# A change to a kernel

A Trainium2 kernel in raw Bass. Each change is traced through the code before it is run; then its result is given, and at the end why.

## The inputs

The reference program's inputs, by name, type and shape:

~~~text
L0_attn_hidden_states: float32 [8, 256, 256]
L0_attn_w_qkv: float32 [256, 768]
L0_attn_b_qkv: float32 [768]
L0_attn_w_proj: float32 [256, 256]
L0_attn_b_proj: float32 [256]
L0_ffn_router_w: float32 [256, 64]
L0_ffn_router_bias: float32 [64]
L0_ffn_wg: float32 [64, 256, 64]
L0_ffn_wu: float32 [64, 256, 64]
L0_ffn_wd: float32 [64, 64, 256]
L0_ffn_swg: float32 [2, 256, 256]
L0_ffn_swu: float32 [2, 256, 256]
L0_ffn_swd: float32 [2, 256, 256]
L1_attn_W_in: float32 [9248, 256]
L1_attn_conv_w: float32 [512, 1, 4]
L1_attn_conv_b: float32 [512]
L1_attn_A_log: float32 [32]
L1_attn_D_param: float32 [512]
L1_attn_dt_bias: float32 [32]
L1_attn_W_out: float32 [256, 512]
L1_ffn_W0: float32 [1024, 256]
L1_ffn_bias0: float32 [1024]
L1_ffn_W1: float32 [256, 1024]
L1_ffn_bias1: float32 [256]
~~~

## The kernel

This version passes the check below. Parts that the changes do not touch are left out, as marked.

~~~python
from contextlib import ExitStack
import concourse.bass as bass
from concourse import mybir
F32 = mybir.dt.float32
F32R = mybir.dt.float32r
BF16 = mybir.dt.bfloat16
F16 = mybir.dt.float16
ALU = mybir.AluOpType
ACT = mybir.ActivationFunctionType
AX = mybir.AxisListType
P = 128
D = 256
KD = D // P
B, S = 8, 256
NT = B * S // P
TOK = B * S
EPS = 1e-5
NH, HD = 16, 16
NE, FE, TOPK = 64, 64, 4
ROUTED = NE * FE // P
SHARED = 4
# ... lines 22 to 36 left out
        self.bank, self.held, self.kept = 0, [[], []], 0
    def next_stage(self):
        self.bank = 1 - self.bank
# ... lines 40 to 84 left out
VW = 2 * HD
FRONT = NT // NCH
FSEQS = FRONT // 2
def stage_front(chip, x, xh, xl, ident, blank, vpad, qk_dram, stack, consts, ins):
    nc = chip.nc
    chip.next_stage()
    NB = 2 * KD
    STEPS = NCH * NB
    PARTBUFS = 3
    with ExitStack() as ctx:
# ... lines 95 to 98 left out
        negmean, var, rstd, shift = (sb(n, [P, NT]) for n in ("negmean", "var", "rstd", "shift"))
# ... lines 100 to 130 left out
        with nc.Block() as block:
            @block.sync
            def _(sp):
# ... lines 134 to 141 left out
                for name in ("identb", "causal_add", "reach", "bproj", "wproj"):
                    sp.dma_start(consts[name][:], ins[name]).then_inc(consts["loaded"], 16)
                for n in range(STEPS):
                    c, blk = n // NB, n % NB
                    sp.wait_ge(qk_parts, n + 1)
                    side, k = blk // KD, blk % KD
                    for run in RUNS:
                        r, z, at = run[side]
                        sp.dma_start(qk_dram[side, k, r:z, :, c * CHUNK:(c + 1) * CHUNK]
# ... lines 151 to 157 left out
                for m in range(STEPS - PARTBUFS, STEPS):
                    sp.wait_ge(qk_stored[m % PARTBUFS], stored_until(m))
            @block.gpsimd
            def _(pool):
                chip.clear_old()
                link = linker(pool, pool_link)
                def deviations(g):
                    pool.wait_ge(var_ready, g + 1)
                    link(nc.gpsimd.tensor_tensor(rstd[:, tiles(g)], var[:, tiles(g)], power[:, tiles(g)], ALU.pow))
                    nc.gpsimd.tensor_tensor(shift[:, tiles(g)], negmean[:, tiles(g)], rstd[:, tiles(g)],
                                            ALU.mult).then_inc(rstd_ready, 1)
                def gaps(c):
                    pairs = vpad[:, tiles(c), :].rearrange("p t (a z) -> p t a z", z=2 * VW)
                    nc.gpsimd.memset(pairs[:, :, :, HD:HD + VW], 0.0).then_inc(gaps_set, 1)
# ... lines 172 to 188 left out
            def _(pe):
# ... lines 190 to 199 left out
                def project(n):
                    c, blk = n // NB, n % NB
                    if n >= 3:
                        pe.wait_ge(qk_whole, n - 2)
                    if blk == 0:
                        pe.wait_ge(lo_ready, (c + 1) * FSEQS)
                    terms = [(w, a, k) for k in range(KD) for w, a in ((wh, xh), (wh, xl), (wl, xh))]
                    for m, (w, a, k) in enumerate(terms):
                        last = nc.tensor.matmul(pq[n % 3][:], w[:, k, blk * P:(blk + 1) * P],
                                                a[:, k, c * CHUNK:(c + 1) * CHUNK],
                                                start=(m == 0), stop=(m == len(terms) - 1))
                    last.then_inc(qk_done, 1)
                def values(t):
                    if t >= 2:
                        pe.wait_ge(v_out, t - 1)
                    terms = [(a, w, k) for k in range(KD) for a, w in ((xh, wh), (xh, wl), (xl, wh))]
                    for m, (a, w, k) in enumerate(terms):
                        last = nc.tensor.matmul(pv[t % 2][:], a[:, k, t * P:(t + 1) * P], w[:, k, 2 * D:],
                                                start=(m == 0), stop=(m == len(terms) - 1))
                    last.then_inc(v_done, 1)
# ... lines 220 to 222 left out
                for c in range(NCH):
                    for blk in range(NB):
                        if blk == NB - 1 and c + 1 < NCH:
                            turn(c + 1)
                        project(c * NB + blk)
                        values(c * NB + blk)
            @block.scalar
            def _(act):
                def normal(g):
                    act.wait_ge(rstd_ready, g + 1)
                    for b in range(g * FSEQS, (g + 1) * FSEQS):
                        if b >= 2:
                            act.wait_ge(xn_turned, b - 1)
                        for i in range(2):
                            t = 2 * b + i
                            last = nc.scalar.activation(xn[:, b % 2, i, :], x[:, t, :], ACT.Identity,
                                                        bias=shift[:, t:t + 1], scale=rstd[:, t:t + 1])
                        last.then_inc(xn_ready, 1)
                def high_part(g):
                    for b in range(g * FSEQS, (g + 1) * FSEQS):
                        act.wait_ge(xn_turned, b + 1)
                        nc.scalar.activation(xh[:, :, b * S:(b + 1) * S], turned[b % 2][:],
                                             ACT.Copy).then_inc(hi_ready, 1)
                def take(n):
# ... lines 247 to 252 left out
                    form = dict(bias=bqk_s[:, blk:blk + 1], scale=1.0 / HD if blk < KD else 1.0)
# ... lines 254 to 265 left out
                            high_part(c + 1)
            @block.vector
            def _(dve):
                link = linker(dve, chain)
                def statistics(g):
                    dve.wait_ge(x_in[g], 16)
                    for t in range(g * FRONT, (g + 1) * FRONT):
                        last = nc.vector.bn_stats(stats[:, t, :], x[:, t, :])
                    link(last)
                    even_mean, even_m2 = stats[:, tiles(g), 1], stats[:, tiles(g), 2]
                    odd_mean, odd_m2 = stats[:, tiles(g), 4], stats[:, tiles(g), 5]
                    both, diff, m2, sq, total = (small[:, i, tiles(g)] for i in range(5))
                    nc.vector.tensor_tensor(both, even_mean, odd_mean, ALU.add)
                    nc.vector.tensor_tensor(m2, even_m2, odd_m2, ALU.add)
                    link(nc.vector.tensor_tensor(diff, even_mean, odd_mean, ALU.subtract))
                    nc.vector.tensor_scalar(negmean[:, tiles(g)], both, -0.5, None, ALU.mult)
                    link(nc.vector.tensor_tensor(sq, diff, diff, ALU.mult))
                    link(nc.vector.scalar_tensor_tensor(total, sq, D / 4.0, m2, ALU.mult, ALU.add))
                    nc.vector.tensor_scalar(var[:, tiles(g)], total, 1.0 / D, EPS, ALU.mult,
                                            ALU.add).then_inc(var_ready, 1)
                def low_parts(g):
                    for b in range(g * FSEQS, (g + 1) * FSEQS):
                        dve.wait_ge(hi_ready, b + 1)
                        nc.vector.tensor_tensor(xl[:, :, b * S:(b + 1) * S], turned[b % 2][:],
                                                xh[:, :, b * S:(b + 1) * S].bitcast(F32),
                                                ALU.subtract).then_inc(lo_ready, 1)
                def split(n):
                    high, mid, _ = (parts[:, n % PARTBUFS, m, :] for m in split_order(n))
                    dve.wait_ge(qk_whole, n + 1)
                    if n >= 2:
                        dve.wait_ge(qk_parts, n - 1)
                    nc.vector.tensor_tensor(rest[:, n % 2, :], whole[:, n % 2, :], high, ALU.subtract
                                            ).then_inc(qk_rest, 1)
                    dve.wait_ge(qk_rest, n + 1)
                    nc.vector.tensor_copy(mid, rest[:, n % 2, :]).then_inc(qk_mid, 1)
                def keep(t):
                    dve.wait_ge(v_done, t + 1)
                    if t % TPC == 0:
                        dve.wait_ge(gaps_set, t // TPC + 1)
                    pairs = vpad[:, t, :].rearrange("p (a z) -> p a z", z=2 * VW)
                    def heads(ap, odd):
                        return ap.rearrange("p (a z) -> p a z", z=2 * HD)[:, :, odd * HD:(odd + 1) * HD]
                    for odd in range(2):
                        at = odd * (VW + HD)
                        last = nc.vector.tensor_tensor(pairs[:, :, at:at + HD], heads(pv[t % 2][:], odd),
                                                       heads(bv[:], odd), ALU.add)
                    last.then_inc(v_out, 1)
                statistics(0)
                dve.wait_ge(raw_loaded, 16)
                nc.vector.tensor_copy(flat(wh[:]), flat(wraw[:])).then_inc(split_done, 1)
                dve.wait_ge(split_done, 1)
                nc.vector.tensor_tensor(flat(wl[:]), flat(wraw[:]), flat(wh[:]).bitcast(F32),
                                        ALU.subtract).then_inc(split_done, 1)
                low_parts(0)
                dve.wait_ge(loaded, 32)
                nc.vector.tensor_scalar(bqk_s[:, 0:KD], bqk[:, 0:KD], 1.0 / HD, None, ALU.mult)
                nc.vector.tensor_copy(bqk_s[:, KD:], bqk[:, KD:]).then_inc(bias_ready, 1)
                statistics(1)
                for c in range(NCH):
                    for blk in range(NB):
                        n = c * NB + blk
                        split(n)
                        if blk == 2 and c + 1 < NCH:
                            low_parts(c + 1)
                        keep(n)
                        if blk == 0 and c + 2 < NCH:
                            statistics(c + 2)
HALF = NH // 2
UNITS = 2 * B
QUADS = 4
HEADS = [2 * g + odd for odd in range(2) for g in range(QUADS)]
# ... lines 337 to 345 stand in the diff
        src = qk_dram[side, k, :, :, seq * S:(seq + 1) * S]
        sp.dma_start(stack[0:ALIBI, u % ROOM, side, :, :],
                     src.rearrange("r (c j) l -> (r c) j l", c=HD)).then_inc(in_loaded[u % ROOM], 16)
FILL_FIRST, FILL_AT = 7, 4
def stage_attention(chip, vpad, qk_dram, stack, consts, y, ident, fill, ins):
    nc = chip.nc
    chip.next_stage()
    STEPS = UNITS * HALF
    LOADS = 2
    with ExitStack() as ctx:
        sb, pb = chip.memory(ctx)
        wproj, bproj, identb, mask, reach = (consts[n] for n in ("wproj", "bproj", "identb", "causal_add", "reach"))
        ones = sb("ones", [P, 2, VW])
        masked = sb("masked", [P, 2, 3 * P])
        highest = sb("highest", [P, 2, HALF, 2])
        shift = sb("shift", [2 * HALF, P])
        short = sb("short", [2 * HALF, PARTS, P], BF16)
        left = sb("left", [2 * HALF, P])
        probT = sb("probT", [P, HELD, 3 * P])
        rinv = sb("rinv", [P, S])
        oT = sb("oT", [P, 2, KD, S])
        ps = [pb(f"ps{n}", [P, 512]) for n in range(S_BANKS)]
# ... lines 368 to 373 stand in the diff
        scored, maxed = chip.sem("scored"), chip.sem("maxed")
        max_turned, shift_out = chip.sem("max_turned"), chip.sem("shift_out")
        split_link, max_split = chip.sem("split_link"), chip.sem("max_split")
        turned, exped, pv_done = chip.sem("turned"), chip.sem("exped"), chip.sem("pv_done")
        inverted, normed = chip.sem("inverted"), chip.sem("normed")
        projected, y_ready = chip.sem("projected"), chip.sem("y_ready")
        def head(n):
            return n // HALF, HEADS[n % HALF]
        with nc.Block() as block:
            @block.sync
            def _(sp):
                def load(u):
                    if u >= ROOM:
                        sp.wait_ge(turned, (u - ROOM + 1) * HALF)
                    load_stack(sp, qk_dram, stack, in_loaded, u)
                def place(u):
                    sp.wait_ge(max_split, u + 1)
                    for part in range(PARTS):
                        row = stack[SHIFT + part:SHIFT + part + 1, u % ROOM, 0, :, :]
                        sp.dma_start(row.rearrange("p j (t l) -> p (j t) l", l=P),
                                     short[:, part, :]).then_inc(shift_loaded[u % 2], 16)
                for u in range(LEAD):
                    place(u)
                for u in range(UNITS):
                    if u + FIRST_UNITS < UNITS:
                        load(u + FIRST_UNITS)
                    if FILL_AT <= u < FILL_AT + FILL_FIRST:
                        fill(sp, u - FILL_AT)
                    if u + LEAD < UNITS:
                        place(u + LEAD)
            @block.gpsimd
            def _(pool):
                chip.clear_old()
                nc.gpsimd.memset(ones[:], 0.0).then_inc(ones_set, 1)
                pool.wait_ge(ones_set, 1)
                for odd in range(2):
                    last = nc.gpsimd.memset(ones[:, odd, odd * HD:(odd + 1) * HD], 1.0)
                last.then_inc(ones_set, 1)
                link = linker(pool, split_link)
                for u in range(UNITS):
                    pool.wait_ge(shift_out, u + 1)
                    if u:
                        pool.wait_ge(shift_loaded[(u - 1) % 2], ((u - 1) // 2 + 1) * PARTS * 16)
                    link(nc.gpsimd.tensor_copy(short[:, 0, :], shift[:]))
                    link(nc.gpsimd.tensor_tensor(left[:], shift[:], short[:, 0, :], ALU.subtract))
                    link(nc.gpsimd.tensor_copy(short[:, 1, :], left[:]))
                    nc.gpsimd.tensor_tensor(short[:, 2, :], left[:], short[:, 1, :], ALU.subtract
                                            ).then_inc(max_split, 1)
            @block.tensor
            def _(pe):
                pe.wait_ge(loaded, 6 * 16)
                pe.wait_ge(ones_set, 2)
                def scores(n):
                    u, h = head(n)
                    if n % HALF == 0:
                        pe.wait_ge(in_loaded[u % ROOM], (u // ROOM + 1) * LOADS * 16)
                    if n >= S_BANKS:
                        pe.wait_ge(maxed, n - S_BANKS + 1)
                    q, k = (stack[0:SHIFT, u % ROOM, side, h, :] for side in range(2))
                    dst = ps[n % S_BANKS]
                    nc.tensor.matmul(dst[:, 0:P], q[:, 0:P], k[:, 0:P], start=True, stop=True)
                    nc.tensor.matmul(dst[:, P:3 * P], q[:, P:S], k, start=True, stop=True,
                                     skip_group_check=True).then_inc(scored, 1)
                def scores_turned(n):
                    u, h = head(n)
                    if n % HALF == 0:
                        pe.wait_ge(shift_loaded[u % 2], (u // 2 + 1) * PARTS * 16)
                    if n >= T_BANKS:
                        pe.wait_ge(exped, n - T_BANKS + 1)
                    q, k = (stack[:, u % ROOM, side, h, :] for side in range(2))
                    dst = pst[n % T_BANKS]
                    nc.tensor.matmul(dst[:, 0:S], k[:, 0:P], q, start=True, stop=False, skip_group_check=True)
                    nc.tensor.matmul(dst[:, 0:P], identb[:], mask[:], start=False, stop=True,
                                     skip_group_check=True)
                    nc.tensor.matmul(dst[:, S:3 * P], k[:, P:S], q[:, P:S], start=True, stop=False,
# ... lines 449 to 490 stand in the diff
                    if 0 <= i < STEPS:
# ... lines 492 to 508 stand in the diff
                        act.wait_ge(pv_done, n // QUADS - 1)
                    nc.scalar.activation(probT[:, n % HELD, :], pst[n % T_BANKS][:, 0:3 * P], ACT.Exp
                                         ).then_inc(exped, 1)
                for i in range(-LEAD * HALF, STEPS):
                    n = i + LEAD * HALF
                    if i >= 0:
                        weigh(i)
                    if n % HALF == AT_TURN and 0 < n <= STEPS:
                        hand_over(n // HALF - 1)
            @block.vector
            def _(dve):
                def maxima(n):
                    u, j = n // HALF, HEADS[n % HALF]
                    dve.wait_ge(scored, n + 1)
                    if n % HALF == 0 and u >= 2:
                        dve.wait_ge(max_turned, u - 1)
                    form = dict(scale=1.0, scalar=-BIG, op0=ALU.add, op1=ALU.max)
                    src, dst = ps[n % S_BANKS], masked[:, n % 2, :]
                    if n >= 2:
                        dve.wait_ge(maxed, n - 1)
                    nc.vector.tensor_tensor_reduce(dst[:, 0:P], src[:, 0:P], reach[:, P:2 * P],
                                                   accum_out=highest[:, u % 2, j, 0:1], **form)
                    nc.vector.tensor_tensor_reduce(dst[:, P:3 * P], src[:, P:3 * P], reach[:],
                                                   accum_out=highest[:, u % 2, j, 1:2], **form).then_inc(maxed, 1)
                def invert(u, half):
                    if half == 0:
                        dve.wait_ge(pv_done, 2 * u + 2)
                        if u:
                            dve.wait_ge(normed, u)
                    cols = slice(half * P, (half + 1) * P)
                    nc.vector.reciprocal(rinv[:, cols], po[u % 2][:, 1, cols]).then_inc(inverted, 1)
                def normalise(u):
                    dve.wait_ge(inverted, 2 * u + 2)
                    nc.vector.tensor_tensor(oT[:, u // 2 % 2, u % 2, :], po[u % 2][:, 0, :], rinv[:],
                                            ALU.mult).then_inc(normed, 1)
                def add(seq):
                    dve.wait_ge(projected, seq + 1)
                    nc.vector.tensor_tensor(y[:, 2 * seq:2 * seq + 2, :], misc[:].rearrange("p (t n) -> p t n", n=D),
# ... lines 547 to 562 stand in the diff
BLANK = 8
BLANKS = SLOT_TILES // BLANK
QUAD = 4
NQ = SLOT_TILES // QUAD
COPIES = 3 * QUAD
DEEP = 3
WEXP = D + P
U32 = mybir.dt.uint32
I32 = mybir.dt.int32
def stage_moe(chip, x, y, ident, xs, xs_clear, fill, ys, t, ins):
    with ExitStack() as room:
        sb, _ = chip.memory(room)
        xh, xl = (sb(name, [P, KD, TOK], F32R) for name in ("xh", "xl"))
        rows = sb("rows", [P, NT, D])
        stage_route(chip, x, rows, xh, xl, y, ident, xs, xs_clear, fill, t, ins)
    with ExitStack() as room:
        sb, _ = chip.memory(room)
        weights = sb("weights", [P, NE, WEXP])
        stage_slots(chip, ident, xs, ys, weights, t, ins)
def stage_route(chip, x, rows, xh, xl, y, ident, xs, xs_clear, fill, t, ins):
    nc = chip.nc
    chip.next_stage()
    TB = 8
    WBLK = 3 * D
    STEPS = SHARED * NCH
    slots, share, owner = t["slots"], t["share"], t["owner"]
    with ExitStack() as ctx:
        sb, pb = chip.memory(ctx)
        wraw = sb("wraw", [P, KD, NE])
        wh = sb("wh", [P, KD, NE], F32R)
        wl = sb("wl", [P, KD, NE], F32R)
        bias = sb("bias", [P, NE])
        sums = sb("sums", [P, 2, P], BF16)
        places = sb("places", [P, 2 * NE + 1])
        logit = sb("logit", [P, NT, NE])
        ranked = sb("ranked", [P, NT, NE + TOPK])
        best = sb("best", [P, NT, 8])
        left = sb("left", [P, NT, NE + TOPK])
        chosen = sb("chosen", [P, NT, NE], BF16)
        expd = sb("expd", [P, NT, NE])
        moved = sb("moved", [P, NT, NE])
        place = sb("place", [P, NT, NE])
        last4 = sb("last4", [P, NT, 8])
        top = sb("top", [P, NT])
        total = sb("total", [P, NT])
        inv = sb("inv", [P, NT])
        count_i = sb("count_i", [P, NE], I32)
        tiles_i = sb("tiles_i", [P, NE], I32)
        scan = sb("scan", [P, 2, 2 * NE])
        over = sb("over", [P, NE])
        offset = sb("offset", [P, NE])
        stats = sb("stats", [P, 2, NT, 6])
        small = sb("small", [P, 5, TPC])
        power = sb("power", [P, TPC])
        negmean, var, rstd, shift = (sb(n, [P, 2, NT]) for n in ("negmean", "var", "rstd", "shift"))
        before = sb("before", [P, NE])
        own = sb("own", [P, 2])
        spot = sb("spot", [P, 3, NT, TOPK], U32)
        sraw = sb("sraw", [P, SHARED, WBLK])
        sh = sb("sh", [P, SHARED, WBLK], F32R)
        sl = sb("sl", [P, SHARED, WBLK], F32R)
        none = sb("none", [P, 1])
        gate = sb("gate", [P, 2, CHUNK])
        prod = sb("prod", [P, 2, CHUNK])
        hh = sb("hh", [P, 2, CHUNK], F32R)
        hl = sb("hl", [P, 2, CHUNK], F32R)
        ps = [pb(f"ranks{n}", [P, TB, NE]) for n in range(2)]
        pn = pb("counts", [P, CHUNK])
        pg = [pb(f"pg{n}", [P, CHUNK]) for n in range(2)]
        pu = pb("pu", [P, CHUNK])
        acc = [pb(f"acc{n}", [P, 2, D]) for n in range(2)]
# ... lines 634 to 652 left out
        with nc.Block() as block:
# ... lines 654 to 662 left out
            def _(pool):
# ... lines 664 to 668 left out
                def deviations(kind, g):
                    pool.wait_ge(var_ready, kind * NCH + g + 1)
                    link(nc.gpsimd.tensor_tensor(rstd[:, kind, tiles(g)], var[:, kind, tiles(g)], power[:], ALU.pow))
                    nc.gpsimd.tensor_tensor(shift[:, kind, tiles(g)], negmean[:, kind, tiles(g)],
# ... lines 673 to 696 left out
            def _(pe):
# ... lines 698 to 708 left out
                def score(g):
                    if g >= 2:
                        pe.wait_ge(logits_out, g - 1)
                    for i in range(TPC):
# ... lines 713 to 715 left out
                        for m, (a, w, k) in enumerate(parts):
# ... lines 717 to 719 left out
                def count(g):
                    for j in range(g * TPC, (g + 1) * TPC):
                        last = nc.tensor.matmul(pn[:, 0:NE], sums[:, 1, :], chosen[:, j, :], start=(j == 0),
                                                stop=(j == NT - 1), skip_group_check=True)
                    if g == NCH - 1:
                        last.then_inc(counted, 1)
                def rank(g):
                    n = g * TPC // TB
                    at = g * TPC % TB
                    last = nc.tensor.matmul(ps[n][:, at:at + TPC, :], sums[:, 0, :], chosen[:, tiles(g), :],
                                            start=(g == 0), stop=False, skip_group_check=True)
                    for j in range(g * TPC, (g + 1) * TPC):
                        for n in range(2):
                            to = max(j + 1 - n * TB, 0)
                            if to < TB:
                                last = nc.tensor.matmul(ps[n][:, to:, :], sums[:, 1, :],
                                                        chosen[:, j:j + 1, :].broadcast_to([P, TB - to, NE]),
                                                        start=(j == 0 and n == 1), stop=(j == (n + 1) * TB - 2),
                                                        skip_group_check=True)
# ... lines 739 to 752 left out
                def hidden(bank, s, col, c, done):
                    tok = bass.ts(c, CHUNK)
                    terms = [(w, a, k) for k in range(KD) for w, a in ((sh, xh), (sh, xl), (sl, xh))]
                    for m, (w, a, k) in enumerate(terms):
                        last = nc.tensor.matmul(bank[:], w[:, s, col + k * P:col + (k + 1) * P], a[:, k, tok],
                                                start=(m == 0), stop=(m == len(terms) - 1))
                    last.then_inc(done, 1)
                def down(c, s):
# ... lines 761 to 763 left out
                    for i in range(TPC):
                        for m, (a, w) in enumerate(((hh, sh), (hh, sl), (hl, sh))):
                            last = nc.tensor.matmul(acc[i // 2][:, i % 2, :], a[:, s % 2, i * P:(i + 1) * P],
                                                    w[:, s, 2 * D:3 * D], start=(s == 0 and m == 0 and i % 2 == 0),
                                                    stop=(s == SHARED - 1 and m == 2), skip_group_check=True)
# ... lines 769 to 784 left out
                nc.tensor.matmul(pn[0:1, 2 * P:3 * P], own[:, 0:1], ident[:], start=True, stop=True,
                                 skip_group_check=True).then_inc(owner_turned, 1)
                down(NCH - 1, SHARED - 1)
            @block.scalar
            def _(act):
                def scaled(dst, src, kind, i):
                    return nc.scalar.activation(dst, src, ACT.Identity, bias=shift[:, kind, i:i + 1],
                                                scale=rstd[:, kind, i:i + 1])
                def high_part(b):
                    act.wait_ge(xn_turned, b + 1)
                    nc.scalar.activation(xh[:, :, b * S:(b + 1) * S], turned[b % len(turned)],
                                         ACT.Copy).then_inc(hi_ready, 1)
# ... lines 797 to 809 left out
                def take(c):
                    act.wait_ge(down_done, (c + 1) * SHARED)
                    for n in range(2):
                        last = nc.scalar.activation(y[:, c * TPC + 2 * n:c * TPC + 2 * n + 2, :], acc[n][:], ACT.Copy)
                    last.then_inc(y_out, 1)
                for n in range(STEPS):
# ... lines 816 to 822 left out
                    nc.scalar.activation(hh[:, n % 2, :], prod[:, n % 2, :], ACT.Copy).then_inc(hi_done, 1)
# ... lines 824 to 830 left out
            def _(dve):
# ... lines 832 to 847 left out
                def add(g):
                    dve.wait_ge(y_scaled, g + 1)
                    link(nc.vector.tensor_tensor(flat(x[:, tiles(g), :]), flat(x[:, tiles(g), :]),
                                                 flat(y[:, tiles(g), :]), ALU.add))
# ... lines 852 to 967 left out
                for n in range(3, STEPS):
# ... lines 969 to 977 left out
def stage_slots(chip, ident, xs, ys, weights, t, ins):
# ... lines 979 to 981 left out
    with ExitStack() as ctx:
# ... lines 983 to 991 left out
        py = [[pb(f"py{n}{k}", [P, QUAD, P]) for k in range(KD)] for n in range(2)]
# ... lines 993 to 1002 left out
        with nc.Block() as block:
# ... lines 1004 to 1039 left out
            def _(pe):
# ... lines 1041 to 1071 left out
                def down(g):
# ... lines 1073 to 1076 left out
                    for s in range(QUAD):
                        for k in range(KD):
                            side = slice(k * FE, (k + 1) * FE)
                            last = nc.tensor.matmul(py[g % 2][k][:, s, :], hT[side, g % 2, s * P:(s + 1) * P],
                                                    expert(g, s)[side, D:], start=True, stop=True)
# ... lines 1082 to 1091 left out
            def _(act):
                def copy(g):
# ... lines 1094 to 1096 left out
                    nc.scalar.activation(xT[:, g % 2, 0:2, :], pt[0][:], ACT.Copy).then_inc(copied[0], 1)
                copy(0)
                for g in range(NQ + 1):
# ... lines 1100 to 1106 left out
                    if g >= 1:
# ... lines 1108 to 1110 left out
                        nc.scalar.activation(yg[:, (g - 1) % 2, :, 0:P], py[(g - 1) % 2][0][:],
                                             ACT.Copy).then_inc(y_out[0], 1)
# ... lines 1113 to 1136 left out
TAPS = 4
# ... lines 1138 to 1142 left out
MID_KINDS = 2
OF_Y, OF_X = range(MID_KINDS)
def stage_mid(chip, x, y, xh, xl, ys, moe, t, ident, ins):
# ... lines 1146 to 1149 left out
    with ExitStack() as ctx:
# ... lines 1151 to 1155 left out
        negmean, var, rstd, shift = (sb(n, [P, MID_KINDS, NT]) for n in ("negmean", "var", "rstd", "shift"))
# ... lines 1157 to 1203 left out
        with nc.Block() as block:
# ... lines 1205 to 1228 left out
            def _(pool):
# ... lines 1230 to 1239 left out
                def deviations(kind, g):
                    pool.wait_ge(var_ready, MID_KINDS * g + kind + 1)
                    link(nc.gpsimd.tensor_tensor(rstd[:, kind, tiles(g)], var[:, kind, tiles(g)], power[:], ALU.pow))
                    nc.gpsimd.tensor_tensor(shift[:, kind, tiles(g)], negmean[:, kind, tiles(g)],
# ... lines 1244 to 1264 left out
            def _(pe):
# ... lines 1266 to 1275 left out
                def project(c, some):
                    pe.wait_ge(lo_ready, c * 2 + 2)
                    for n in some:
                        blk = order(c)[n]
                        if n < 3:
                            after(pe, taken, c * CB_IN)
                        else:
                            pe.wait_ge(taken, c * CB_IN + (n - 2))
                        for m, (w, a, k) in enumerate(parts):
                            last = nc.tensor.matmul(pin[n % 3][:], w[:, k, blk * P:(blk + 1) * P],
                                                    a[:, k, bass.ts(c, CHUNK)],
                                                    start=(m == 0), stop=(m == len(parts) - 1))
                        last.then_inc(proj_done, 1)
                def values(c, some):
                    for v in some:
                        pe.wait_ge(silu_done, c * NC + (v + 1))
                        if v >= 2:
                            pe.wait_ge(val_out, c * NC + (v - 1))
                        else:
                            after(pe, val_out, c * NC)
                        for n in range(TPC):
                            last = nc.tensor.transpose(pv[v % 2][:, n * P:(n + 1) * P],
                                                       valT[:, v % 2, n * P:(n + 1) * P], ident[:])
                        last.then_inc(val_turned, 1)
                def body(c):
                    project(c, range(CB_IN))
                    values(c, (0, 1))
                    turn(c + 1)
                    values(c, (2, 3))
# ... lines 1305 to 1315 left out
                project(LAST, range(3))
# ... lines 1317 to 1320 left out
                project(LAST, range(3, CB_IN))
# ... lines 1322 to 1324 left out
                values(LAST, (0, 1))
# ... lines 1326 to 1330 left out
                values(LAST, (2, 3))
            @block.scalar
            def _(act):
                def scaled(dst, src, kind, i):
                    return nc.scalar.activation(dst, src, ACT.Identity, bias=shift[:, kind, i:i + 1],
                                                scale=rstd[:, kind, i:i + 1])
# ... lines 1337 to 1346 left out
                def high_part(g):
                    for b in range(2 * g, 2 * g + 2):
                        act.wait_ge(xn_turned, b + 1)
                        nc.scalar.activation(xh[:, :, b * S:(b + 1) * S], turned[b % 2][:],
                                             ACT.Copy).then_inc(hi_ready, 1)
                def take(c, some):
                    for n in some:
# ... lines 1354 to 1357 left out
                        if blk < NC:
                            if c:
                                act.wait_ge(silu_done, (c - 1) * NC + blk + 1)
                            nc.scalar.activation(pad[:, blk, :, TAPS - 1:], halves, ACT.Copy)
                            last = nc.scalar.activation(conv[:, blk, :, :], halves, ACT.Identity,
                                                        bias=chan[:, blk, TAPS:TAPS + 1],
                                                        scale=chan[:, blk, TAPS - 1:TAPS])
# ... lines 1365 to 1382 left out
                def values(c, v):
                    act.wait_ge(val_turned, c * NC + v + 1)
                    nc.scalar.activation(val[:, v, c * TPC:(c + 1) * TPC, :],
                                         pv[v % 2][:].rearrange("p (t n) -> p t n", n=P), ACT.Copy).then_inc(val_out, 1)
# ... lines 1387 to 1391 left out
                for c in range(LAST):
# ... lines 1393 to 1397 left out
                    for v in range(2):
                        values(c, v)
# ... lines 1400 to 1403 left out
                    for v in range(2, NC):
                        values(c, v)
# ... lines 1406 to 1410 left out
                link(nc.scalar.activation(flat(soft[:]), flat(soft[:]), ACT.Exp, scale=-1.0))
# ... lines 1412 to 1416 left out
                for v in range(2):
                    values(LAST, v)
                for v in range(2, NC):
                    silu(LAST, v)
                for v in range(2, NC):
                    values(LAST, v)
# ... lines 1423 to 1452 left out
                def add(g):
                    dve.wait_ge(y_scaled, g + 1)
                    link(nc.vector.tensor_tensor(flat(x[:, tiles(g), :]), flat(x[:, tiles(g), :]),
                                                 flat(y[:, tiles(g), :]), ALU.add))
# ... lines 1457 to 1521 left out
GROUPS = 4
PER = 2 * GROUPS
ORDER = [2 * g + odd for odd in range(2) for g in range(GROUPS)]
# ... lines 1525 to 1531 left out
def stage_ssm_heads(chip, x, xh, xl, y, t, ins):
# ... lines 1533 to 1539 left out
    with ExitStack() as ctx:
# ... lines 1541 to 1562 left out
        py = [pb(f"py{n}", [P, CHUNK]) for n in range(2)]
# ... lines 1564 to 1589 left out
        with nc.Block() as block:
# ... lines 1591 to 1627 left out
            def _(pool):
# ... lines 1629 to 1632 left out
                for odd in range(2):
                    nc.gpsimd.memset(pick[:, odd, odd * SHD:(odd + 1) * SHD], 1.0).then_inc(pick_set, 1)
# ... lines 1635 to 1644 left out
                def values(b, j):
                    h = ORDER[j]
                    at = h % 2 * SHD
                    nc.gpsimd.tensor_copy(padded[:, j, :, at:at + SHD], val[:, b, :, h * SHD:(h + 1) * SHD]
                                          ).then_inc(v_ready, 1)
# ... lines 1650 to 1656 left out
                for j in range(GROUPS):
                    values(0, j)
                for j in range(GROUPS, PER):
                    split(0, j)
                for j in range(GROUPS, PER):
                    values(0, j)
                for b in range(1, NC):
                    for j in range(PER):
                        split(b, j)
                    for half in range(2):
                        pool.wait_ge(y_done, (b - 1) * 2 * NCH + 2 * (NCH - 1) + half + 1)
                        for j in range(half * GROUPS, (half + 1) * GROUPS):
                            values(b, j)
            @block.tensor
            def _(pe):
# ... lines 1672 to 1691 left out
                def project(bank, n, what, done):
                    _, c, j = place(n)
                    parts = [(w, a, k) for k in range(KD) for w, a in ((wh, xh), (wh, xl), (wl, xh))]
                    for m, (w, a, k) in enumerate(parts):
                        col = (what * KD + k) * P
                        last = nc.tensor.matmul(bank[:], w[:, j, col:col + P], a[:, k, c * CHUNK:(c + 1) * CHUNK],
                                                start=(m == 0), stop=(m == len(parts) - 1))
                    last.then_inc(done, 1)
# ... lines 1700 to 1709 left out
                def outputs(n):
                    b, c, j = place(n)
                    chunk, odd = n // PER, j // GROUPS
# ... lines 1713 to 1716 left out
                    if not odd and chunk >= 2:
                        pe.wait_ge(z_out, chunk - 1)
                    bank = py[chunk % 2]
                    for i in range(TPC):
                        for g in range(GROUPS):
                            last = nc.tensor.matmul(
                                bank[g * 32:(g + 1) * 32, i * P:(i + 1) * P],
                                padded[:, odd * GROUPS + g, c * TPC + i, :],
                                mixT[:, (n - GROUPS + 1 + g) % KEEP, i * P:(i + 1) * P],
                                start=(not odd and i == 0), stop=(odd == 1), skip_group_check=True)
                    for q in range(BPC):
                        at = (c * BPC + q) * 2 * SHD
                        for g in range(GROUPS):
                            head = b * PER + ORDER[odd * GROUPS + g]
                            last = nc.tensor.matmul(
                                bank[g * 32:(g + 1) * 32, q * S + P:(q + 1) * S],
                                sums(head)[:, at:at + 2 * SHD], cS[:, (n - GROUPS + 1 + g) % KEEP, q, :],
                                start=False, stop=(odd == 1), skip_group_check=True)
# ... lines 1735 to 1738 left out
                for n in range(HEAD_STEPS + 2):
                    if n < HEAD_STEPS:
# ... lines 1741 to 1747 left out
                        project(pbT, n, 0, b_done)
                        if n >= 1:
                            pe.wait_ge(c_out, n)
                        project(pcT, n, 1, c_done)
# ... lines 1752 to 1756 left out
            def _(act):
# ... lines 1758 to 1773 left out
                for q in range(B):
# ... lines 1775 to 1778 left out
                    nc.scalar.activation(early[:, :, at], src[:, 0:EARLY, :], ACT.Copy)
                    nc.scalar.activation(late[:, :, at], src[:, EARLY:SH, :], ACT.Copy).then_inc(sums_out[0], 1)
                for n in range(HEAD_STEPS):
# ... lines 1782 to 1785 left out
                    nc.scalar.activation(bT[:, n % 2, :], pbT[:], ACT.Copy).then_inc(b_out, 1)
# ... lines 1787 to 1871 left out
BACK_KINDS = 3
LN_Y, LN_X, LN_END = range(BACK_KINDS)
def stage_back(chip, t, x, y, xh, ident, ins):
# ... lines 1875 to 1880 left out
    with ExitStack() as ctx:
# ... lines 1882 to 1894 left out
        negmean, var, rstd, shift = (sb(n, [P, BACK_KINDS, NT]) for n in ("negmean", "var", "rstd", "shift"))
        xn16 = sb("xn16", [P, 2, 2, D], F16)
        xn = sb("xn", [P, 2, 2, D])
        po = [pb(f"po{n}", [P, 2, D]) for n in range(2)]
# ... lines 1899 to 1904 left out
        projected, y_in = chip.sem("projected"), chip.sem("y_in")
# ... lines 1906 to 1921 left out
        with nc.Block() as block:
# ... lines 1923 to 1935 left out
            def _(pool):
# ... lines 1937 to 1939 left out
                for kind, g in order:
                    pool.wait_ge(var_ready, until(kind, g))
                    link(nc.gpsimd.tensor_tensor(rstd[:, kind, tiles(g)], var[:, kind, tiles(g)], power[:], ALU.pow))
                    nc.gpsimd.tensor_tensor(shift[:, kind, tiles(g)], negmean[:, kind, tiles(g)],
                                            rstd[:, kind, tiles(g)], ALU.mult).then_inc(rstd_ready, 1)
            @block.tensor
            def _(pe):
                def project(b):
                    if b >= 2:
                        pe.wait_ge(y_in, b - 1)
                    for i in range(2):
                        for blk in range(NC):
                            last = nc.tensor.matmul(po[b % 2][:, i, :], zT[:, blk, (2 * b + i) * P:(2 * b + i + 1) * P],
                                                    wout[:, blk, :], start=(blk == 0), stop=(blk == NC - 1))
                    last.then_inc(projected, 1)
# ... lines 1955 to 1964 left out
                def up(g, n):
# ... lines 1966 to 1973 left out
                    for i, (w, k) in enumerate(parts):
# ... lines 1975 to 1978 left out
                def down(g, n):
# ... lines 1980 to 1983 left out
                    for i in range(TPC):
                        for j, w in enumerate((wh, wl)):
                            last = nc.tensor.matmul(acc[i // 2][:, i % 2, :], hid[:, m % DEEP_HID, i * P:(i + 1) * P],
                                                    w[:, n, D:2 * D], start=(n == 0 and j == 0 and i % 2 == 0),
                                                    stop=(n == NFH - 1 and j == 1), skip_group_check=True)
                    last.then_inc(down_done, 1)
                pe.wait_ge(out_loaded, 16)
                for b in range(NCH * PAIRS_C):
                    project(b)
# ... lines 1993 to 2002 left out
            def _(act):
                def take(b):
                    act.wait_ge(projected, b + 1)
                    nc.scalar.activation(y[:, 2 * b:2 * b + 2, :], po[b % 2][:], ACT.Copy).then_inc(y_in, 1)
                def scaled(dst, src, kind, i):
                    return nc.scalar.activation(dst, src, ACT.Identity, bias=shift[:, kind, i:i + 1],
                                                scale=rstd[:, kind, i:i + 1])
# ... lines 2010 to 2014 left out
                def normal(b):
# ... lines 2016 to 2021 left out
                    nc.scalar.activation(xn[:, b % 2, :, :], xn16[:, b % 2, :, :], ACT.Copy).then_inc(xn_ready, 1)
                def high_part(b):
                    act.wait_ge(xn_turned, b + 1)
                    nc.scalar.activation(xh[:, :, b * S:(b + 1) * S], turned[b % 2][:], ACT.Copy).then_inc(hi_ready, 1)
# ... lines 2026 to 2032 left out
                for n in range(NFH):
                    act.wait_ge(raw_loaded[n // (NFH // 2)], 16)
                    nc.scalar.activation(wh[:, n, :], wraw[:, n, :], ACT.Copy).then_inc(w_high, 1)
# ... lines 2036 to 2083 left out
                def add(g, scaled):
                    dve.wait_ge(scaled, 2 * (g + 1))
                    return nc.vector.tensor_tensor(flat(x[:, tiles(g), :]), flat(x[:, tiles(g), :]),
                                                   flat(y[:, tiles(g), :]), ALU.add)
# ... lines 2088 to 2126 left out
def program(nc, io):
    with ExitStack() as mem:
# ... lines 2129 to 2146 left out
        with ExitStack() as att:
            sb, _ = chip.memory(att)
            vpad = sb("vpad", [P, NT, NH * VW])
            stack = sb("stack", [STACK, ROOM, 2, HALF, S], BF16)
            consts = {
                "wproj": sb("wproj", [P, KD, D]),
# ... lines 2153 to 2160 left out
            with ExitStack() as first:
                sb, _ = chip.memory(first)
                xh, xl = (sb(name, [P, KD, TOK], F32R) for name in ("xh", "xl"))
                stage_front(chip, x, xh, xl, ident, blank, vpad, qk_dram, stack, consts, io)
            stage_attention(chip, vpad, qk_dram, stack, consts, y, ident, fill, io)
# ... lines 2166 to 2173 left out
def layouts(a):
# ... lines 2175 to 2185 left out
    out["wproj"] = a["L0_attn_w_proj"].reshape(KD, P, D).transpose(1, 0, 2)
# ... lines 2187 to 2194 left out
    halves = alibi.reshape(2 * PARTS, 2, 2, HALF, S).transpose(0, 2, 1, 3, 4)
    out["alibi"] = np.concatenate([halves] * (ROOM // 2), axis=1)
    low = np.tril(np.ones((P, P), bool))
# ... lines 2198 to 2213 left out
    sums = np.ones((P, 2, P), np.float32)
# ... lines 2215 to 2257 left out
~~~

## The check

Each version is built for the chip and then run in the instruction-level simulator with its race detector on. The run must end, and the outputs must be finite and agree with the reference within bounds. A version can fail by a data race, a semaphore race, a deadlock, NaN or inf, wrong values, a read of memory that it has not written, or a refusal by the build. The simulator fills memory that was never written with NaN and refuses most reads of bytes that still belong to an earlier tile. The race detector takes semaphore waits and drains, with what follows from them, as order. Queue order serves between TensorE's matmuls and transposes, except in the row-tile case below; on another engine it does not order a compute instruction's write after an earlier compute instruction's read, whatever the distance. It also counts as data races, when nothing orders them, two engines on one PSUM bank and 32-partition quadrant, reads included; two matmuls from different row tiles of one tiling mode into one bank and quadrant; and two Pool instructions in which different Q7 cores both read or both write the same 16 partitions, the cores being counted from each operand's start partition. A wait on an engine's compute instruction covers its earlier compute instructions. Most reads of SBUF or PSUM bytes last written under another tensor's name are refused, padding included.

## Change 1, to the kernel above

~~~diff
--- before.py
+++ after.py
@@ -337,9 +337,11 @@
 ROOM = 6
 LEAD = 2
 FIRST_UNITS = 4
-HELD = 8
+HELD = 12
 S_BANKS, T_BANKS = 2, 3
-LAG_PV, AT_TURN, AT_NORM, AT_PROJ, AT_ADD = 2, 0, 3, 5, 6
+LAG_PV, AT_TURN, AT_NORM, AT_PROJ, AT_ADD = 2, 0, 5, 7, 11
+SLICES = 4
+TAIL = 12
 def load_stack(sp, qk_dram, stack, in_loaded, u):
     seq, k = u // 2, u % 2
     for side in range(2):
@@ -368,6 +370,7 @@
         pst = [pb(f"pst{n}", [P, 512]) for n in range(T_BANKS)]
         po = [pb(f"po{n}", [P, 2, S]) for n in range(2)]
         misc = pb("misc", [P, 512])
+        max_t = pst[0][0:2 * HALF, 3 * P:4 * P]
         ones_set = chip.sem("ones_set")
         loaded, in_loaded = consts["loaded"], consts["in_loaded"]
         shift_loaded = [chip.sem("shift_loaded") for _ in range(2)]
@@ -449,42 +452,42 @@
                                      skip_group_check=True)
                     nc.tensor.matmul(dst[:, S:3 * P], identb[:], mask[:], start=False, stop=True,
                                      skip_group_check=True).then_inc(turned, 1)
-                def values(n):
+                def values(n, piece):
                     u, odd = n // HALF, n % HALF // QUADS
                     seq, k = u // 2, u % 2
-                    pe.wait_ge(exped, n + 1)
-                    if not odd and u >= 2:
-                        pe.wait_ge(normed, u - 1)
-                    for m, (lo, col) in enumerate(((0, 0), (P, S))):
-                        for side in range(2):
-                            for g in range(QUADS):
-                                h = k * HALF + 2 * g + odd
-                                left_side = (vpad[:, 2 * seq + m, h * VW:(h + 1) * VW], ones[:, odd, :])[side]
-                                last = nc.tensor.matmul(
-                                    po[u % 2][g * VW:(g + 1) * VW, side, lo:S], left_side,
-                                    probT[:, (n - QUADS + 1 + g) % HELD, col:col + S - lo],
-                                    start=(not odd and m == 0 and side == 0), stop=(odd == 1 and m == 1),
-                                    skip_group_check=True)
-                    last.then_inc(pv_done, 1)
+                    if piece == 0:
+                        pe.wait_ge(exped, n + 1)
+                        if not odd and u >= 2:
+                            pe.wait_ge(normed, u - 1)
+                    m, side = piece // 2, piece % 2
+                    lo, col = ((0, 0), (P, S))[m]
+                    for g in range(QUADS):
+                        h = k * HALF + 2 * g + odd
+                        left_side = (vpad[:, 2 * seq + m, h * VW:(h + 1) * VW], ones[:, odd, :])[side]
+                        last = nc.tensor.matmul(
+                            po[u % 2][g * VW:(g + 1) * VW, side, lo:S], left_side,
+                            probT[:, (n - QUADS + 1 + g) % HELD, col:col + S - lo],
+                            start=(not odd and m == 0 and side == 0), stop=(odd == 1 and m == 1),
+                            skip_group_check=True)
+                    if piece == SLICES - 1:
+                        last.then_inc(pv_done, 1)
                 def turn(u):
                     pe.wait_ge(maxed, (u + 1) * HALF)
                     if u:
                         pe.wait_ge(shift_out, u)
-                    seq = (u - 4) // 2
-                    if seq >= 0:
-                        pe.wait_ge(y_ready, seq + 1)
-                    nc.tensor.transpose(misc[0:2 * HALF, 0:P], highest[:, u % 2, :, :].rearrange("p j t -> p (j t)"),
+                    nc.tensor.transpose(max_t, highest[:, u % 2, :, :].rearrange("p j t -> p (j t)"),
                                         ident[:]).then_inc(max_turned, 1)
-                def project(seq):
-                    pe.wait_ge(normed, 2 * seq + 2)
-                    pe.wait_ge(shift_out, min(2 * seq + 4, UNITS))
-                    for t in range(2):
-                        for k in range(KD):
-                            last = nc.tensor.matmul(misc[:, t * D:(t + 1) * D], oT[:, seq % 2, k, t * P:(t + 1) * P],
-                                                    wproj[:, k, :], start=(k == 0), stop=(k == KD - 1),
-                                                    skip_group_check=True)
-                    last.then_inc(projected, 1)
-                for i in range(-LEAD * HALF, STEPS + HALF):
+                def project(seq, piece):
+                    t, k = piece // KD, piece % KD
+                    if piece == 0:
+                        pe.wait_ge(normed, 2 * seq + 2)
+                        if seq:
+                            pe.wait_ge(y_ready, seq)
+                    last = nc.tensor.matmul(misc[:, t * D:(t + 1) * D], oT[:, seq % 2, k, t * P:(t + 1) * P],
+                                            wproj[:, k, :], start=(k == 0), stop=(k == KD - 1), skip_group_check=True)
+                    if piece == SLICES - 1:
+                        last.then_inc(projected, 1)
+                for i in range(-LEAD * HALF, STEPS + TAIL):
                     n = i + LEAD * HALF
                     if n < STEPS:
                         scores(n)
@@ -492,17 +495,19 @@
                         scores_turned(i)
                     if n % HALF == AT_TURN and 0 < n <= STEPS:
                         turn(n // HALF - 1)
-                    if i - LAG_PV >= 0 and (i - LAG_PV) % QUADS == QUADS - 1 and i - LAG_PV < STEPS:
-                        values(i - LAG_PV)
-                    if i % HALF == AT_PROJ and i >= 2 * HALF and i // HALF % 2 == 0:
-                        project(i // HALF // 2 - 1)
+                    j = i - LAG_PV - QUADS + 1
+                    if 0 <= j < STEPS:
+                        values(j // QUADS * QUADS + QUADS - 1, j % QUADS)
+                    j = i - 2 * HALF - AT_PROJ
+                    if j >= 0 and j % (2 * HALF) < SLICES:
+                        project(j // (2 * HALF), j % (2 * HALF))
             @block.scalar
             def _(act):
                 def hand_over(u):
                     act.wait_ge(max_turned, u + 1)
                     if u:
                         act.wait_ge(max_split, u)
-                    nc.scalar.activation(shift[:], misc[0:2 * HALF, 0:P], ACT.Copy, scale=-1.0).then_inc(shift_out, 1)
+                    nc.scalar.activation(shift[:], max_t, ACT.Copy, scale=-1.0).then_inc(shift_out, 1)
                 def weigh(n):
                     act.wait_ge(turned, n + 1)
                     if n >= HELD:
@@ -547,16 +552,16 @@
                                             bproj[:].unsqueeze(1).broadcast_to([P, 2, D]), ALU.add
                                             ).then_inc(y_ready, 1)
                 dve.wait_ge(loaded, 6 * 16)
-                for i in range(-LEAD * HALF, STEPS + HALF):
+                for i in range(-LEAD * HALF, STEPS + TAIL):
                     n = i + LEAD * HALF
                     if n < STEPS:
                         maxima(n)
-                    if i % HALF in (AT_NORM, AT_NORM + 1) and i >= HALF:
+                    if i % HALF in (AT_NORM, AT_NORM + 1) and HALF <= i < STEPS + HALF:
                         invert(i // HALF - 1, i % HALF - AT_NORM)
-                    if i % HALF == AT_NORM + 1 and i >= HALF:
+                    if i % HALF == AT_NORM + 1 and HALF <= i < STEPS + HALF:
                         normalise(i // HALF - 1)
-                    if i % HALF == AT_ADD and i >= 2 * HALF and i // HALF % 2 == 0:
-                        add(i // HALF // 2 - 1)
+                    if i >= 2 * HALF + AT_ADD and (i - AT_ADD) % (2 * HALF) == 0:
+                        add((i - AT_ADD) // (2 * HALF) - 1)
 OVER = NE
 SLOT_TILES = NE + OVER
 SLOT_ROWS = SLOT_TILES * P
~~~

### Trace

1. The hunks, in order.
   - Constants: HELD goes from 8 to 12 (`probT` slots). AT_NORM, AT_PROJ and AT_ADD become 5, 7 and 11. SLICES = 4 and TAIL = 12 are new.
   - `max_t` is a view of `pst[0]`, partitions 0:16, columns 384:512. The maxima transpose used to write `misc[0:16, 0:P]`.
   - PE `values` is cut into four pieces: `po`, `probT`, waits on exped and normed, increment of pv_done.
   - PE `turn` writes `max_t` and loses its y_ready wait.
   - PE `project` is cut into four pieces on `misc`. The shift_out wait goes and a y_ready wait arrives.
   - PE loop: new range and new piece schedule.
   - ACT `hand_over` reads `max_t`.
   - DVE loop: new range and new conditions for invert, normalise and add.

2. HELD = 12. `weigh(n)` writes slot n % 12, last read by quad n//4 - 3, so pv_done >= n//4 - 2 is needed. The code waits `pv_done, n // QUADS - 1`, which is stricter. For n = 12 it asks for 2 (quads 0 and 1), where quad 0 alone was enough. For n = 127 it asks for 30, where 29 would do. The slot overwrite is ordered. Within `values`, `(n - QUADS + 1 + g) % HELD` for n = 15 gives slots 0, 1, 2, 3, which match weigh(12..15). `probT` grows by 4 x 1536 bytes = 6 KiB per partition. The full total cannot be formed, since other tensors are in left-out lines.

3. Does the stricter wait deadlock with the sliced values? Piece 3 of `values(7)` comes at j = 7, so i = 12. PE at i = 12 first does scores_turned(12), which waits exped >= 10. ACT supplies that through weigh(9), which needs pv_done >= 1. `values(3)` piece 3 sits at i = 8, and its exped >= 4 is met early. weigh(12) then needs the piece at i = 12, whose gate exped >= 8 is behind it. No cycle arises here.

4. Coverage of the values loop. j = i - 5. j = 0..3 gives n = 3, pieces 0..3 at i = 5..8, and j = 127 gives values(127, 3) at i = 132, inside the range end of 140. Pieces keep the order m0 side0, m0 side1, m1 side0, m1 side1, as before. The start flag falls only on even-quad piece 0, as before, and other matmuls between pieces target other banks. pv_done rises by 1 per quad.

5. Norm, project and add. For u = 1, invert and normalise run at DVE i = 21 and 22. They need pv_done 4, from values(15, 3) at PE i = 20. project(0, 0) is at i = 23 and waits normed >= 2; pieces run to i = 26. add(0) is at DVE i = 27. The last set is values(127, 3) at 132, invert(15) at 133 and 134, project(7, 0..3) at 135..138, and add(7) at (139 - 11)/16 - 1 = 7, i = 139. All fit below 140. The guard `i < STEPS + HALF` stops an invert(16) at i = 141, which is outside the range in any case. Waits point to earlier or equal loop positions, so this closes.

6. `misc` now has PE project and DVE add only. project(seq, 0) waits y_ready >= seq, so add(seq - 1) has finished reading the bank. add waits projected >= seq + 1, placed on the last piece. The removed shift_out wait guarded the old transposed maxima in `misc`, which no longer live there. For `oT`, normalise(4) at DVE i = 46 overwrites what project(0) read, and DVE's own add(0) at i = 27 waited for projected >= 1. That closes too.

7. `max_t` shares a 2 KiB bank with `pst[0][:, 0:384]`. Column overlap is none: scores fill 0:384 and max_t is 384:512. The transpose clears has_written bits for quadrant 0. The groups in that bank are issued whole within scores_turned, so no partial sum is lost. Values are sound.

8. Question: is the transpose ordered against ACT's `weigh` reads of the same bank? Take i = 0, n = 16. PE issues scores(16), then scores_turned(0) into pst[0] with `then_inc(turned, 1)`, then turn(1). turn(1) waits `maxed, 16` and `shift_out, 1`, then transposes into pst[0], partitions 0:16. ACT at i = 0 runs weigh(0): it waits turned >= 1 and reads `pst[0][:, 0:3P]`, all quadrants.

9. What could order weigh(0) before turn(1)?
   - maxed >= 16 comes from DVE maxima(15), which depends on scored and earlier maxed, none on exped.
   - shift_out >= 1 is hand_over(0), issued by ACT at i = -8, before weigh(0).
   - scores_turned(0) has no exped wait, because n < T_BANKS.
   - The first exped wait on PE is in scores_turned(3), later in the queue.

   The other way, weigh(0) waits only for turned = 1, incremented before the transpose. Nothing orders the pair in either direction.

10. A middle trip: i = 24, turn(4). scores_turned(24) waited exped >= 22, so weigh(0..21) are done. weigh(24) reads pst[0] and may run beside the transpose. At i = 8, scores_turned(8) waited exped >= 6, and weigh(6), on pst[0], is still open. In every triple i-2, i-1, i one number is a multiple of 3, so each turn with i >= 0 and weighs still to run has such a partner, except where another wait covers it; the values waits reach only exped >= i - 4.

11. The opposite side: hand_over(1) reads pst[0] on ACT after weigh(0). PE scores_turned(3) writes pst[0] after exped >= 1, which weigh(0) gives before hand_over(1). That read is also unordered with the PE write. In the old code both transfers used `misc`, away from the `pst` banks.

12. Does disjointness of columns help? The Trainium skill's PSUM page says collision goes by bank and 32-partition quadrant, TensorE write against ScalarE read included, even on disjoint columns. Quadrant 0 is common to the transpose and weigh(0). The check counts this as a data race.

13. Weighing: slices, slots, the tail and the waits on `misc` hold, with no deadlock found. The fault is the unordered pair turn(1) and weigh(0) on the pst[0] bank. It is present on every schedule as a missing order, first at i = 0, before any output is compared. The forecast is a race report on PSUM.

Verdict before the run: it fails with a data race (chance of passing: 4 in 100).

### Result

The version failed with a data race.

~~~text
PsumBankConflict: PSUM bank conflict (core 0): Activation READ(pst0_76) and the earlier PE WRITE(pst0_76) both use PSUM bank 2, partitions 0-31, and nothing orders them: the earlier instruction is PE instruction #264 and engine Activation is only synchronized with PE instructions through #263.
Prior Instruction I-1152 :  PE Matmult wait:S[shift_out_88]>=1 out=[dt.float32@pst0_76_set+384:[[512, 16], [1, 128]]] in=[dt.float32@ident_set:[[128, 128], [1, 128]], dt.float32@highest_67_set+16:[[32, 128], [1, 16]]] start_tensor_calc=True stop_tensor_calc=True is_transpose=True tile_size=(128, 32) tile_position=(0, 0)  update:S[max_turned_87]++1
Current Instruction I-2799 : ACT Activation wait:S[turned_91]>=1 out=[dt.float32@probT_71_set:[[4608, 128], [1, 384]]] in=[dt.float32@pst0_76_set:[[512, 128], [1, 384]], 0, 1, 0] func=ActivationFunctionType.Exp  update:S[exped_92]++1
~~~

## Trying a fix

Steps 8 to 12 found this: I-1152, PE #264, is turn(1), and I-2799 is weigh(0); `turned` orders it only through #263. The hand_over read in step 11 is exposed too. `ps[1]` is idle at each turn, so only scores(n+1) must wait for `shift_out`.

~~~diff
--- before.py
+++ after.py
@@ -371,5 +371,5 @@
         po = [pb(f"po{n}", [P, 2, S]) for n in range(2)]
         misc = pb("misc", [P, 512])
-        max_t = pst[0][0:2 * HALF, 3 * P:4 * P]
+        max_t = ps[1][0:2 * HALF, 3 * P:4 * P]
         ones_set = chip.sem("ones_set")
         loaded, in_loaded = consts["loaded"], consts["in_loaded"]
@@ -433,4 +433,6 @@
                     if n >= S_BANKS:
                         pe.wait_ge(maxed, n - S_BANKS + 1)
+                    if n > HALF and n % HALF == 1:
+                        pe.wait_ge(shift_out, n // HALF)
                     q, k = (stack[0:SHIFT, u % ROOM, side, h, :] for side in range(2))
                     dst = ps[n % S_BANKS]
~~~

At n = 8(u+1), turn(u) waits for `maxed` n, so maxima(n-1) has left `ps[1]`; maxima(n) reads `ps[0]`. scores(n+1) then waits for hand_over(u), which orders maxima(n+1) too. The new risk is a deadlock: hand_over needs weigh(i), whose pv_done count is met by the piece issued at i, before the wait at i+1. Columns 384:512 are free and no bank is added. A hidden fault in the slices or in left-out lines remains possible. Chance of passing: 88 in 100.

The patched version passed the check.

The pass confirms that `ps[1]` with the wait in `scores` orders the transpose and the `hand_over` read; it was not run on a chip. This cures the fault. It gives up overlap: each of the 15 turns before the last holds the next odd `scores` until `hand_over` is done, behind a `weigh` from `i = 0` on. The `shift_out` wait in `turn` is now redundant. The slices and `HELD` stay.

## Why change 1 failed

The deciding rule is in the check and in the Trainium skill's PSUM page: two engines on one bank and 32-partition quadrant conflict where nothing orders them, even on disjoint columns. Before the change the transpose and `hand_over` used `misc`, a bank that `weigh` never reads, and `y_ready` and `shift_out` waits kept them apart from the projections.

A chip would be harmed whenever the two accesses overlap: the page gives `PSUM_COLLISION`, status 1004 and mostly wrong reads.

The trace in hindsight. Steps 8, 9 and 12 decided it, and they hold.

Step 3 is false where it says "weigh(9), which needs pv_done >= 1". The wait stands under `if n >= HELD` with `HELD = 12`, so `weigh(9)` has no `pv_done` wait; the first is in `weigh(12)`, for 2. Its conclusion of no cycle stands.

Step 11's second unordered pair, `hand_over(1)` reading `pst[0]` against the write of `scores_turned(3)`, follows from the code but is not in the message. In the patched version `hand_over` reads `ps[1]`, and `scores(n + 1)` waits for it. The failing run stops at the first conflict, so it did not settle the `probT` slots and the slice order; the patched version keeps that code and passed. Step 2 left the space total unformed because of left-out lines; the failing version was already built and run, so the space sufficed.

To carry over. When a small PSUM result moves into spare columns of another tile's bank, check that every access of another engine to that bank and quadrant is ordered in one direction or the other, by a wait, a drain or what follows from them, because disjoint columns do not separate them.
